# A change to a kernel

A Trainium2 kernel in raw Bass for eight cores. Each change is traced through the code before it is run; then its result is given, and at the end why.

## The inputs

The reference program's inputs, by name, type and shape, before any split over the cores:

~~~text
x: float32 [8, 128, 256]
ctx_2048: float32 [8, 128, 256]
mask_BxS2_bk0: bool [8, 128]
L0_xattn_W_qkv: float32 [768, 256]
L0_xattn_W_o: float32 [256, 256]
L0_xattn_beta_q: float32 []
L0_xattn_beta_k: float32 []
L0_xattn_gate: float32 []
L0_xattn_log_tau: float32 []
L0_ffn_gate_w: float32 [256, 8]
L0_ffn_w1: float32 [8, 256, 128]
L0_ffn_b1: float32 [8, 128]
L0_ffn_w2: float32 [8, 128, 256]
L0_ffn_b2: float32 [8, 256]
L0_ffn_shared_w1: float32 [256, 256]
L0_ffn_shared_b1: float32 [256]
L0_ffn_shared_w2: float32 [256, 256]
L0_ffn_shared_b2: float32 [256]
L1_xattn_Wq: float32 [256, 256]
L1_xattn_Wk: float32 [256, 256]
L1_xattn_Wv: float32 [256, 256]
L1_ffn_gate_w: float32 [8, 256]
L1_ffn_w1: float32 [8, 256, 176]
L1_ffn_w3: float32 [8, 256, 176]
L1_ffn_w2: float32 [8, 176, 256]
L1_ffn_sw1: float32 [256, 352]
L1_ffn_sw3: float32 [256, 352]
L1_ffn_sw2: float32 [352, 256]
L2_ffn_router_w: float32 [64, 256]
L2_ffn_gate_up_proj: float32 [64, 128, 256]
L2_ffn_down_proj: float32 [64, 256, 64]
L2_ffn_shared_gate_w: float32 [64, 256]
L2_ffn_shared_up_w: float32 [64, 256]
L2_ffn_shared_down_w: float32 [256, 64]
L2_ffn_shared_expert_gate_w: float32 [1, 256]
L3_xattn_Wh: float32 [2, 128, 128]
L3_xattn_wg_w: float32 [256, 256]
L3_xattn_wo_w: float32 [256, 256]
L3_xattn_gn_gamma: float32 [256]
L3_xattn_gn_beta: float32 [256]
L3_ffn_w_gate: float32 [256, 8]
L3_ffn_w_gate_up: float32 [8, 256, 256]
L3_ffn_w_down: float32 [8, 128, 256]
L3_ffn_w_sh_gate_up: float32 [256, 1024]
L3_ffn_w_sh_down: float32 [512, 256]
~~~

## The kernel

This version passes the check below. Parts that the changes do not touch are left out, as marked.

~~~python
from contextlib import ExitStack
import concourse.bass as bass
from concourse import mybir
F32 = mybir.dt.float32
F32R = mybir.dt.float32r
U8 = mybir.dt.uint8
ALU = mybir.AluOpType
ACT = mybir.ActivationFunctionType
AX = mybir.AxisListType
P = 128
D = 256
K = D // P
CORES = 8
B = 8
SQ = P // B
T = B * P
LN_EPS = 1e-5
RMS_EPS = 1e-6
GN_EPS = 1e-3
HEADS1 = 32
HD1 = D // HEADS1
G4 = 4 * HD1
GROUPS1 = D // G4
PAIR = 2 * SQ
STEP = 3 * SQ
HALF = HEADS1 // K
TASKS = [(0, 1, True), (1, 1, True), (2, 1, True), (4, 1, False), (3, 1, True), (5, 1, False), (6, 2, False)]
TASK_BANKS = [0, 1, 0, 4, 1, 0, 1]
SORT_TASKS, GAP_TASK, END_TASK = [0, 1, 2], 3, 4
TASKS_AFTER = [[5], [6]]
TURNS_AFTER = [[], [0], [1], [2], [3]]
SUMS_AFTER = {0: (0, 3), 2: (3, 6), 3: (6, 8)}
CLIP = 54
NEG = -3.0e38
class Ffn:
    def __init__(self, experts, unit, shared, gate_rows, top, up, act, widths, shared_last=False):
        self.experts, self.gate_rows, self.top, self.up, self.act = experts, gate_rows, top, up, act
        rows = [(unit, e) for e in range(experts)]
        rows = rows + [(shared, experts)] if shared_last else [(shared, None)] + rows
        edges = [sum(u for u, _ in rows[:i]) for i in range(len(rows) + 1)]
        self.groups, at = [], 0
        for width in widths:
            cut = [(max(a, at), min(b, at + width), e) for a, b, (_, e) in zip(edges, edges[1:], rows)]
            self.groups.append(Group(up, at, width, [(a - at, b - a, e) for a, b, e in cut if b > a]))
            at += width
        assert at == edges[-1]
class Group:
    def __init__(self, up, first, width, segments):
        self.up, self.first, self.width, self.segments = up, first, width, segments
        self.chunks = [(a, min(P, width - a)) for a in range(0, width, P)]
        self.down_at = up * K * width
        self.down_cols = len(self.chunks) * D
        self.cols = self.down_at + self.down_cols
FFN = [
    Ffn(8, 128, 256, 8, 2, 1, ACT.Gelu, [256, 512, 384, 128]),
    Ffn(8, 176, 352, 8, 2, 2, ACT.Silu, [352, 512, 512, 256, 128]),
    Ffn(64, 64, 64, 65, 8, 2, ACT.Silu, [512] * 7 + [384, 192], shared_last=True),
    Ffn(8, 128, 512, 8, 2, 2, ACT.Silu, [512, 512, 384, 128]),
]
GROUPS = [g for f in FFN for g in f.groups]
BASE = [sum(len(f.groups) for f in FFN[:n]) for n in range(len(FFN) + 1)]
MAXW = 512
UPW = max(g.down_at for g in GROUPS)
DOWNW = max(g.down_cols for g in GROUPS)
SPLIT0 = BASE[1]
POOL_SPLIT = [BASE[1], BASE[1] + 1]
UP_SLOTS, DOWN_SLOTS = 3, 4
HIGH_SLOTS = 3
WARM_START = 6
WARM_SUM = [0, 5, 3]
WARM_TURN = [0, 0, 5, 2, 0, 2, 3, 5]
WARM_TURNED = 1
WARM_QUERIES, WARM_WEIGHTS, WARM_GROUP_NORM = 1, 3, 8
WH_AT = 3 * K * D
WHT_AT = WH_AT + K * P
GATE_AT = []
_at = WHT_AT + K * P
for _f in FFN:
    GATE_AT.append(_at)
    _at += K * _f.gate_rows
REST_W = _at
F0_HIDDEN = sum(g.width for g in FFN[0].groups)
EARLY = 2 * K * D + 2 * K * D + F0_HIDDEN + 5 * B * HEADS1
SPLIT_BLOCKS = [2 * n + 1 for n in range(1, len(FFN))]
def program(nc, x_in, ident_in, coef_in, attn0_in, ctx_t, ctx_n, kv_in, rest_in, mask_in, b1_in, b2_in,
            gamma_in, beta_in, decay_in, headmask_in, w_in, out):
    with ExitStack() as ctx:
        def sb(name, shape, dt=F32):
            return ctx.enter_context(nc.sbuf_tensor(name, shape, dt))
        def sem(name):
            return ctx.enter_context(nc.semaphore(name))
        x = sb("x", [P, D])
        xn = sb("xn", [P, D])
        xt = sb("xt", [P, K, P])
        stat, mv = sb("stat", [P, 6]), sb("mv", [P, 2])
        var_eps, rstd, mhalf = sb("var_eps", [P, 1]), sb("rstd", [P, 1]), sb("mhalf", [P, 1])
# ... lines 97 to 99 left out
        def sb_early(name, shape):
            return early.enter_context(nc.sbuf_tensor(name, shape, F32))
# ... lines 102 to 107 left out
        with nc.sbuf_tensor("kf", [P, B, D], F32) as kf:
            pass
        wup_l1 = sb("wup_l1", [P, UPW], F32R)
        with nc.sbuf_tensor("kt", [P, K, T], F32) as kt:
# ... lines 112 to 115 left out
        ct = sb("ct", [P, K, T])
        cn = sb("cn", [P, B, D])
        rest_w = sb("rest_w", [P, REST_W])
# ... lines 119 to 134 left out
        with nc.sbuf_tensor("ksq", [P, B, D], F32) as ksq:
            pass
        v3 = sb("v3", [P, B, D])
# ... lines 138 to 142 left out
        with nc.sbuf_tensor("avn", [P, D], F32) as avn:
# ... lines 144 to 146 left out
        e1 = phase1.enter_context(nc.sbuf_tensor("e1", [P, 4, 512], F32))
        qx = phase1.enter_context(nc.sbuf_tensor("qx", [P, K, B // 2, HALF, 2 * SQ], F32))
# ... lines 149 to 151 left out
        wr, wgam, wbet, yn = sb("wr", [P, D]), sb("wgam", [P, D]), sb("wbet", [P, D]), sb("yn", [P, D])
# ... lines 153 to 157 left out
        ps = ctx.enter_context(nc.psum_tensor("ps", [P, 8, 512], F32))
# ... lines 159 to 175 left out
        v3_ps, v3_ready, diag_zero = sem("v3_ps"), sem("v3_ready"), sem("diag_zero")
# ... lines 177 to 183 left out
        vals_ps, sk_ready, mixed_out = sem("vals_ps"), sem("sk_ready"), [sem("mixed_out0"), sem("mixed_out1")]
# ... lines 185 to 193 left out
        wg_ps, wr_ready, wgb_ready, a_ps, a_ready, at_ps, ad_ready, o3_ps = (sem(n) for n in (
            "wg_ps", "wr_ready", "wgb_ready", "a_ps", "a_ready", "at_ps", "ad_ready", "o3_ps"))
        gn_ready, gnr_ready, y3_ready, y3t_ps = (sem(n) for n in ("gn_ready", "gnr_ready", "y3_ready", "y3t_ps"))
        y3t_ready = [sem("y3t_ready0"), sem("y3t_ready1")]
        def rest(n, k):
            return rest_w[:, (n * K + k) * D:(n * K + k + 1) * D]
        def router(n, k):
            a = GATE_AT[n] + k * FFN[n].gate_rows
            return rest_w[:, a:a + FFN[n].gate_rows]
        def up_parts(g):
            n = GROUPS[g].down_at
            return n // 2, n
        def lows(g):
            return len([i for i in range(SPLIT0, g + 1) if i not in POOL_SPLIT])
        def pool_lows(g):
            return len([i for i in range(SPLIT0, g + 1) if i in POOL_SPLIT])
        def row_spans(group):
            full = sum(P for _, size in group.chunks if size == P)
            spans = [(group.width - full, slice(full, full + P))] if full < group.width else []
            return spans + ([(P, slice(0, full))] if full else [])
        def xt_count(block):
            return block + 1 if block < 4 else block
        def keys(b):
            return slice(b * P, (b + 1) * P)
        def batches(j):
            b, n, _ = TASKS[j]
            return slice(b, b + n)
        def tasks_for(first, end):
            return max(j for j, (b, n, _) in enumerate(TASKS) if b < end and b + n > first) + 1
        def with_values(j):
            return len([t for t in TASKS[:j + 1] if t[2]])
        def own(windows):
            if len(windows.shape) == 3:
                return windows.rearrange("p k (b t) -> p k b t", t=STEP)[:, :, :, 0:SQ]
            return windows.rearrange("p (b t) -> p b t", t=STEP)[:, :, 0:SQ]
        def window(b):
            a = b * STEP - b % 2 * SQ
            return slice(a, a + PAIR)
        def pair(b):
            return slice(b // 2 * PAIR, (b // 2 + 1) * PAIR)
        UNITS = [(c, w) for c in range(K) for w in range(B // 2)]
        def mixed(c, r):
            return (rr[:, c, r, :, :].rearrange("p h (b t) -> p h b t", t=SQ),
                    ps[:, 4 + 2 * c + r, :].rearrange("p (b h t) -> p h b t", b=B, h=4))
        def unit_parts(u):
            return [slice(0, 1), slice(1, 2)] if u + 1 == len(UNITS) else [slice(0, 2)]
        def score_banks(u):
            return 2 * (u % 2)
        GATE_BANK, UP_BANK, HT_BANK, Y_BANK, X_BANK = 0, 2, 4, 6, 7
        Q_BANKS, AV_BANKS, Z_BANKS = [2, 5], [5, 3], [0, 3]
        TOKEN_BANKS = [UP_BANK, X_BANK]
        HEAD_BANKS, TURN_BANKS = [2, 5], [5, 1]
        block_ = ctx.enter_context(nc.Block())
        @block_.sync
        def _(sp):
# ... lines 249 to 252 left out
            for k in range(K):
                sp.dma_start(ct[:, k, :], ctx_t[k * P:(k + 1) * P, :]).then_inc(ld_ct[k], 16)
            for k in range(K):
                sp.dma_start(kv_w[:, k, :], kv_in[:, k * 2 * D:(k + 1) * 2 * D]).then_inc(ld_kv[k], 16)
            sp.dma_start(cn[:, :, :], ctx_n.rearrange("b p d -> p b d")).then_inc(ld_cn, 16)
            sp.dma_start(attn0_w[:, 1, :, :].rearrange("p k d -> p (k d)"), attn0_in[:, K * D:2 * K * D]).then_inc(ld_wo, 16)
            sp.dma_start(rest_w[:, :], rest_in).then_inc(ld_rest, 16)
            def load_up(g):
                n, last = GROUPS[g].down_at, g - UP_SLOTS
                if 0 <= last < SPLIT0:
                    sp.wait_ge(up_ps, last + 1)
                elif last in POOL_SPLIT:
                    sp.wait_ge(wup_rest, pool_lows(last))
                elif last >= SPLIT0:
                    sp.wait_ge(wup_lo, lows(last))
                sp.dma_start(up_ring[:, g % UP_SLOTS, 0:n], w_in[g][:, 0:n]).then_inc(up_loaded[g % UP_SLOTS], 16)
            def load_down(g):
                a, n, last = GROUPS[g].down_at, GROUPS[g].down_cols, g - DOWN_SLOTS
                if last >= 0:
                    sp.wait_ge(dn_ps, last + 1)
                sp.dma_start(down_ring[:, g % DOWN_SLOTS, 0:n], w_in[g][:, a:a + n]).then_inc(down_loaded[g % DOWN_SLOTS], 16)
# ... lines 274 to 296 left out
        SMALL = 16 * 7
        @block_.gpsimd
        def _(pool):
# ... lines 300 to 302 left out
            pool.memset(qd[:, :, :], 0.0).then_inc(diag_zero, 1)
            def power(block):
                pool.wait_ge(mv_ready, block + 1)
                pool.tensor_tensor(rstd[:, :], var_eps[:, :], mhalf[:, :], ALU.pow).then_inc(rstd_ready, 1)
            def key_squares(j):
                pool.wait_ge(kf_ready, j + 1)
                pool.tensor_tensor(ksq[:, batches(j), :], kf[:, batches(j), :], kf[:, batches(j), :], ALU.mult).then_inc(ksq_ready, 1)
# ... lines 310 to 317 left out
            def low_up(g):
                half, n = up_parts(g)
                for p, c in enumerate((slice(0, half), slice(half, n))):
                    pool.wait_ge(wup_hi, 2 * (g - SPLIT0) + 1 + p)
                    last = pool.tensor_tensor(wup_l[g % 2][:, c], up_ring[:, g % UP_SLOTS, c], wup_h[g % HIGH_SLOTS][:, c].bitcast(F32),
                                              ALU.subtract)
                last.then_inc(wup_rest, 1)
# ... lines 325 to 329 left out
            for block in (3, 4, 5, 6):
                power(block)
            pool.wait_ge(wr_ready, 1)
            pool.wait_ge(ld_small, SMALL)
            pool.tensor_tensor(wgam[:, :], wr[:, :], gam[:, :], ALU.mult).then_inc(wgb_ready, 1)
            pool.tensor_tensor(wbet[:, :], wr[:, :], bet[:, :], ALU.mult).then_inc(wgb_ready, 1)
            pool.wait_ge(gn_ready, 1)
            pool.tensor_tensor(rstd[:, :], var_eps[:, :], mhalf[:, :], ALU.pow).then_inc(gnr_ready, 1)
            power(7)
        @block_.tensor
        def _(pe):
            def stay_busy(steps, bank=X_BANK):
                for _ in range(steps):
                    pe.matmul(ps[:, bank, 0:P], spare[:, :], spare[:, :], start=True, stop=True)
            def turn(block):
                stay_busy(WARM_TURN[block], bank=UP_BANK + 1 if block == 2 else X_BANK)
                for k in range(K):
                    half = xn[:, k * P:(k + 1) * P]
                    pe.wait_ge(xn_ready, 2 * block + k + 1)
                    pe.transpose(ps[:, TOKEN_BANKS[k], 0:P], half, ident[:, :]).then_inc(xt_ps[k], 1)
                    if block in SPLIT_BLOCKS:
                        last = pe.transpose(ps[:, HT_BANK, k * P:(k + 1) * P], half, ident[:, :])
                if block in SPLIT_BLOCKS:
                    last.then_inc(xth_ps, 1)
                stay_busy(WARM_TURNED, bank=UP_BANK + 1)
            def tokens(block, k):
                pe.wait_ge(xt_ready[k], xt_count(block))
                return xt[:, k, :]
            def project(dst, w, source):
                for k in range(K):
                    last = pe.matmul(dst, source(k), w(k), start=k == 0, stop=k == K - 1)
                return last
            def own_products(dst, weights, moving, steps, ready=()):
                for k in range(steps):
                    if k:
                        for signal in ready:
                            pe.wait_ge(*signal)
                    for i in range(2):
                        for b in range(i, B, 2):
                            last = pe.matmul(dst(pair(b)), weights(k, window(b)), moving(k, b),
                                             start=i == 0 and k == 0, stop=i == 1 and k == steps - 1)
                return last
            def own_keys(bank, ready=()):
                return own_products(lambda rows: ps[rows, bank, 0:P], lambda k, c: qd[:, k, c],
                                    lambda k, b: ct[:, k, keys(b)], K, ready)
            def own_context(bank):
                return own_products(lambda rows: ps[rows, bank, 0:D], lambda _, c: ed[:, c], lambda _, b: cn[:, b, :], 1)
            def residual(block):
                if block:
                    pe.wait_ge(x_added, block)
                else:
                    pe.wait_ge(ld_x, 16)
                pe.matmul(ps[:, Y_BANK, 0:D], ident[:, :], x[:, :], start=True, stop=False)
# ... lines 383 to 396 left out
            def key_turns(w):
                pe.wait_ge(kf_ready, tasks_for(2 * w, 2 * w + 2))
                if w == 0:
                    pe.wait_ge(gt_ready, 1)
                else:
                    pe.wait_ge(kt_ready, w)
                for k in range(K):
                    for t in range(2):
                        last = pe.transpose(ps[:, X_BANK, (2 * k + t) * P:(2 * k + t + 1) * P],
                                            kf[:, 2 * w + t, k * P:(k + 1) * P], ident[:, :])
                last.then_inc(kt_ps, 1)
# ... lines 408 to 440 left out
            def up(g):
                group, slot = GROUPS[g], g % UP_SLOTS
                if g >= 2:
                    pe.wait_ge(h_ready, g - 1)
                if g < SPLIT0:
                    pe.wait_ge(up_loaded[slot], 16 * (g // UP_SLOTS + 1))
                    project(ps[:, UP_BANK + g % 2, 0:group.width],
                            lambda k: up_ring[:, slot, k * group.width:(k + 1) * group.width], lambda k: xt[:, k, :]).then_inc(up_ps, 1)
                    return
                i = g - SPLIT0
                pe.wait_ge(wup_hi, 2 * i + 2)
                if g in POOL_SPLIT:
                    pe.wait_ge(wup_rest, pool_lows(g))
                else:
                    pe.wait_ge(wup_lo, lows(g))
                high, low = wup_h[g % HIGH_SLOTS], wup_l[g % 2]
                parts = [(k, xt_h, half) for k in range(K) for half in (high, low)] + [(k, xt_l, high) for k in range(K)]
                for m in range(2):
                    dst = ps[:, (GATE_BANK, UP_BANK)[m] + g % 2, 0:group.width]
                    for p, (k, src, half) in enumerate(parts):
                        if g in BASE and m == 0 and src is xt_l:
                            pe.wait_ge(xl_ready, BASE.index(g))
                        a = (m * K + k) * group.width
                        last = pe.matmul(dst, src[:, k, :], half[:, a:a + group.width], start=p == 0, stop=p == len(parts) - 1)
                last.then_inc(up_ps, 1)
            def hidden_turn(g):
                pe.wait_ge(h_ready, g + 1)
                if g >= 2:
                    pe.wait_ge(ht_ready, g - 1)
                for a, size in GROUPS[g].chunks:
                    last = pe.transpose(ps[0:size, HT_BANK + g % 2, a:a + P], hid[:, g % 2, a:a + size], ident[:, :])
                last.then_inc(ht_ps, 1)
            def down(g, first, last_group):
                group, slot = GROUPS[g], g % DOWN_SLOTS
                pe.wait_ge(ht_ready, g + 1)
                pe.wait_ge(down_loaded[slot], 16 * (g // DOWN_SLOTS + 1))
                for c, (a, size) in enumerate(group.chunks):
                    last = pe.matmul(ps[:, Y_BANK, 0:D], ht[0:size, g % 2, a:a + P], down_ring[0:size, slot, c * D:(c + 1) * D],
                                     start=first and c == 0, stop=last_group and c == len(group.chunks) - 1)
                last.then_inc(dn_ps, 1)
            def experts(n):
                f, count, g0 = FFN[n], len(FFN[n].groups), BASE[n]
                if n == 2:
                    pe.wait_ge(v3_ready, 2)
                if n < 3:
                    stay_busy(WARM_SUM[n], bank=GATE_BANK)
                    residual(2 * n + 1)
                if n == 2:
                    pe.wait_ge(v3_ready, 4)
                turn(2 * n + 1)
                if n == 0:
                    pe.wait_ge(ld_rest, 16)
                project(ps[:, HT_BANK + 1, 0:f.gate_rows], lambda k: router(n, k), lambda k: tokens(2 * n + 1, k)).then_inc(lg_ps, 1)
                if n:
                    pe.wait_ge(xh_ready, n)
                for i in range(count + 2):
                    if i < count:
                        up(g0 + i)
                    if 1 <= i <= count:
                        hidden_turn(g0 + i - 1)
                    if n == 0 and i < len(TASKS_AFTER):
                        for j in TASKS_AFTER[i]:
                            keys_values(j)
                    if n == 0 and i == 0:
                        pe.wait_ge(gate_ready, 1)
                        pe.transpose(ps[0:f.experts + 1, X_BANK, 0:P], gates[:, 0:f.experts + 1], ident[:, :]).then_inc(gt_ps, 1)
                    if n == 0 and i == 1:
                        pe.wait_ge(ld_small, SMALL)
                        pe.wait_ge(gt_ready, 1)
                        pe.matmul(ps[:, Y_BANK, 0:D], gt[:, :], b2[:, :], start=False, stop=False)
                    if n == 0 and i < len(TURNS_AFTER):
                        for w in TURNS_AFTER[i]:
                            key_turns(w)
                    if i >= 2:
                        down(g0 + i - 2, n == 3 and i == 2, i == count + 1)
            def attend1():
                pe.wait_ge(kt_ready, B // 2)
                turn(2)
                project(ps[:, 2, 0:D], lambda k: rest(0, k), lambda k: tokens(2, k)).then_inc(q1_ps, 1)
                def values(b):
                    last = project(ps[:, 4 + (b - B // 2) // 2, b % 2 * D:(b % 2 + 1) * D], lambda k: kv_w[:, k, D:2 * D],
                                   lambda k: ct[:, k, keys(b)])
                    if b % 2:
                        last.then_inc(vals_ps, 1)
                for b in range(B // 2, B - 1):
                    values(b)
                stay_busy(WARM_QUERIES)
                pe.wait_ge(qn_ready, 1)
                for k in range(K):
                    last = pe.transpose(ps[:, Y_BANK, k * P:(k + 1) * P], qn[:, k * P:(k + 1) * P], ident[:, :])
                last.then_inc(qnt_ps, 1)
                values(B - 1)
                def scores(u):
                    c, w = UNITS[u]
                    pe.wait_ge(kt_ready, w + 1)
                    pe.wait_ge(qx_ready, u + 1)
                    if u >= 2:
                        pe.wait_ge(sk_ready, u - 1)
                    for t in range(2):
                        last = pe.matmul(ps[:, score_banks(u) + t, 0:HALF * SQ], kt[:, c, keys(2 * w + t)],
                                         qx[:, c, w, :, t * SQ:(t + 1) * SQ], start=True, stop=True)
                    last.then_inc(s1_ps, 1)
                def mix(u):
                    c, w = UNITS[u]
                    if u == 0:
                        pe.wait_ge(vo_ready, B // 2 + 2)
                    if u == len(UNITS) // 2:
                        pe.wait_ge(qx_ready, len(UNITS))
                    for t in range(2):
                        b = 2 * w + t
                        if t < len(unit_parts(u)):
                            pe.wait_ge(e1_ready, u + t + 1)
                        for r in range(2):
                            for s in range(2):
                                a = t * HALF * SQ + (2 * r + s) * 4 * SQ
                                last = pe.matmul(ps[2 * G4 * s:2 * G4 * (s + 1), 4 + 2 * c + r, b * 4 * SQ:(b + 1) * 4 * SQ],
                                                 vo[:, b, 4 * c + 2 * r + s, :], e1[:, u % 4, a:a + 4 * SQ],
                                                 start=True, stop=True)
                    last.then_inc(o1_ps, 1)
                def output_turn(c):
                    for r in range(2):
                        pe.wait_ge(mixed_out[r], c + 1)
                    for h in range(4):
                        for r in range(2):
                            last = pe.transpose(ps[:, 4 + 2 * c + h // 2, (h % 2 * 2 + r) * P:(h % 2 * 2 + r + 1) * P], rr[:, c, r, h, :],
                                                ident[:, :])
                    last.then_inc(rrt_ps, 1)
                for u in range(len(UNITS) + 2):
                    if u < len(UNITS):
                        scores(u)
                    if u >= 2:
                        mix(u - 2)
                output_turn(0)
                output_turn(1)
            def values3(b):
                for h in range(2):
                    at_ = (b % 2) * D + h * P
                    last = pe.matmul(ps[:, b // 2, at_:at_ + P], ct[:, h, keys(b)],
                                     rest_w[:, WH_AT + h * P:WH_AT + (h + 1) * P], start=True, stop=True)
                if b % 2:
                    last.then_inc(v3_ps, 1)
            def attend2():
                for b in range(4):
                    values3(b)
                turn(4)
                pe.wait_ge(qd_ready[0], 2)
                own_keys(4, ready=[(qd_ready[1], 2)]).then_inc(sc_ps, 1)
                for b in range(4, B):
                    values3(b)
                pe.wait_ge(ex_ready, 2)
                pe.transpose(ps[:, 5, 0:P], ex[:, :], ident[:, :]).then_inc(ept_ps, 1)
                stay_busy(WARM_WEIGHTS)
                pe.wait_ge(ed_ready, 2)
                own_context(Y_BANK).then_inc(y_ps, 1)
            def retain():
                for h in range(2):
                    wt = rest_w[:, WHT_AT + h * P:WHT_AT + (h + 1) * P]
                    last = pe.matmul(ps[:, 5, h * P:(h + 1) * P], wt, wt, start=True, stop=True)
                last.then_inc(g3_ps, 1)
                turn(6)
                pe.wait_ge(g3_ready, 1)
                for h in range(2):
                    pe.matmul(ps[:, Z_BANKS[h], 0:P], g3[:, h, :], tokens(6, h), start=True, stop=True).then_inc(z3_ps[h], 1)
                residual(6)
                for h in range(2):
                    pe.wait_ge(qd_ready[h], 3)
                    own_products(lambda rows: ps[rows, HEAD_BANKS[h], 0:P], lambda _, c: qd[:, h, c],
                                 lambda _, b: ct[:, h, keys(b)], 1).then_inc(a_ps, 1)
                for h in range(2):
                    pe.wait_ge(a_ready, h + 1)
                    last = pe.matmul(ps[:, 3, h * SQ:(h + 1) * SQ], a_own[:, h * P:(h + 1) * P], headmask[:, HALF:HALF + SQ],
                                     start=True, stop=True)
                last.then_inc(at_ps, 1)
                project(ps[:, 1, 0:D], lambda k: rest(1, k), lambda k: xt[:, k, :]).then_inc(wg_ps, 1)
                pe.wait_ge(ad_ready, 1)
                pe.wait_ge(v3_ready, 4)
                for h in range(2):
                    cols = slice(h * P, (h + 1) * P)
                    last = own_products(lambda rows: ps[rows, 4, cols], lambda _, c: qd[:, h, c], lambda _, b: v3[:, b, cols], 1)
                last.then_inc(o3_ps, 1)
                stay_busy(WARM_GROUP_NORM)
                for k in range(K):
                    pe.wait_ge(y3_ready, k + 1)
                    pe.transpose(ps[:, TURN_BANKS[k], 0:P], yn[:, k * P:(k + 1) * P], ident[:, :]).then_inc(y3t_ps, 1)
                for k in range(K):
                    pe.wait_ge(y3t_ready[k], 1)
                    last = pe.matmul(ps[:, Y_BANK, 0:D], qt[:, k, :], rest(2, k), start=False, stop=k == K - 1)
                last.then_inc(y_ps, 1)
            attend0()
# ... lines 630 to 637 left out
        def _(act):
            def copy(dst, src):
                return act.activation(dst, src, ACT.Copy)
            def keys_values(j):
                b, n, values = TASKS[j]
                act.wait_ge(kv_ps, j + 1)
                copy(kf[:, batches(j), :].rearrange("p b d -> p (b d)"), ps[:, TASK_BANKS[j], 0:n * D]).then_inc(kf_ready, 1)
                if j == 0:
                    act.wait_ge(const_ready, 3)
                if values:
                    copy(vo[:, b, :, 0:G4], ps[:, TASK_BANKS[j], D:2 * D].rearrange("p (g e) -> p g e", e=G4)).then_inc(vo_ready, 1)
            def key_copy(w):
                act.wait_ge(kt_ps, w + 1)
                copy(kt[:, :, 2 * w * P:2 * (w + 1) * P],
                     ps[:, X_BANK, :].rearrange("p (k t) -> p k t", k=K)).then_inc(kt_ready, 1)
            def mixed_copy(c, r):
                act.wait_ge(o1_ps, 4 * c + 4)
                copy(*mixed(c, r)).then_inc(mixed_out[r], 1)
            def x_copy(block):
                act.wait_ge(xn_ready, 2 * (block + 1))
                copy(x[:, :], ps[:, Y_BANK, 0:D]).then_inc(x_added, 1)
            def table(function):
                act.activation(unused[:, :], rms_eps[:, :], function)
            def weights_out(n):
                act.wait_ge(ept_ps, n)
                if n == 1:
                    act.wait_ge(diag_zero, 2)
                copy(own(ed[:, :]), ps[:, 5, 0:P].rearrange("p (b t) -> p b t", t=SQ)).then_inc(ed_ready, 1)
            def high_up(g):
                half, n = up_parts(g)
                act.wait_ge(up_loaded[g % UP_SLOTS], 16 * (g // UP_SLOTS + 1))
                if g - HIGH_SLOTS >= SPLIT0:
                    act.wait_ge(up_ps, g - HIGH_SLOTS + 1)
                for c in (slice(0, half), slice(half, n)):
                    copy(wup_h[g % HIGH_SLOTS][:, c], up_ring[:, g % UP_SLOTS, c]).then_inc(wup_hi, 1)
            def experts(n):
                f, count, g0 = FFN[n], len(FFN[n].groups), BASE[n]
                if n:
                    act.wait_ge(xth_ps, n)
                    copy(xt_h[:, :, :].rearrange("p k t -> p (k t)"), ps[:, HT_BANK, 0:D]).then_inc(xh_ready, 1)
                if n == 3:
                    x_copy(7)
                act.wait_ge(nlm_ready, n + 1)
                if f.top == 2:
                    act.activation(le[:, 0:f.experts], lg[:, 0:f.experts], ACT.Tanh, bias=nlm[:, :]).then_inc(le_ready, 1)
                else:
                    act.activation(le[:, f.experts:f.gate_rows], lg[:, f.experts:f.gate_rows], ACT.Exp, scale=-1.0)
                    act.activation(le[:, 0:f.experts], lg[:, 0:f.experts], ACT.Exp, bias=nlm[:, :]).then_inc(le_ready, 1)
                    table(f.act)
                for i in range(count + 1):
                    if i < count:
                        g = g0 + i
                        w = GROUPS[g].width
                        if g >= 2:
                            act.wait_ge(h_ready, g - 1)
                        if n == 0:
                            act.wait_ge(z_ready, g + 1)
                            src = zb[:, g % 2, 0:w]
                        else:
                            act.wait_ge(up_ps, g + 1)
                            src = ps[:, GATE_BANK + g % 2, 0:w]
                        scale = rstd[:, :] if n else 1.0
                        act.activation(s_act[:, g % 2, 0:w], src, f.act, scale=scale).then_inc(s_ready, 1)
                    if n == 0 and i < len(TASKS_AFTER):
                        for j in TASKS_AFTER[i]:
                            keys_values(j)
                    if n == 0 and i == 0:
                        act.wait_ge(gt_ps, 1)
                        copy(gt[:, :], ps[0:f.experts + 1, X_BANK, 0:P]).then_inc(gt_ready, 1)
                    if n == 0 and i == count:
                        act.wait_ge(kss_ready, len(SUMS_AFTER))
                        act.activation(k_a[:, :], kss[:, :], ACT.Sqrt, bias=rms_eps[:, :], scale=1.0 / HD1).then_inc(key_roots, 1)
                    if n == 0 and i < len(TURNS_AFTER):
                        for w in TURNS_AFTER[i]:
                            key_copy(w)
                    if i >= 1 and (n or i < count):
                        g = g0 + i - 1
                        group = GROUPS[g]
                        act.wait_ge(ht_ps, g + 1)
                        if g >= 2:
                            act.wait_ge(dn_ps, g - 1)
                        for rows, c in row_spans(group):
                            last = copy(ht[0:rows, g % 2, c], ps[0:rows, HT_BANK + g % 2, c])
                        last.then_inc(ht_ready, 1)
                    if n and i < count - 1 and g0 + i + 3 < len(GROUPS):
                        high_up(g0 + i + 3)
                if n and g0 + count + 2 < len(GROUPS):
                    high_up(g0 + count + 2)
            def first_groups(n):
                high_up(BASE[n])
                high_up(BASE[n] + 1)
# ... lines 729 to 739 left out
            act.wait_ge(avt_ps, 1)
            copy(avt[:, 0, :], ps[:, AV_BANKS[0], 0:P]).then_inc(av_ready[0], 1)
            x_copy(1)
            keys_values(GAP_TASK)
            keys_values(END_TASK)
            experts(0)
            def values(i):
                b = B // 2 + 2 * i
                act.wait_ge(vals_ps, i + 1)
                copy(vo[:, b:b + 2, :, 0:G4].rearrange("p b g e -> p (b g) e"),
                     ps[:, 4 + i, :].rearrange("p (g e) -> p g e", e=G4)).then_inc(vo_ready, 1)
            first_groups(1)
            x_copy(2)
            act.wait_ge(q1_ps, 1)
            act.wait_ge(rstd_ready, 3)
            act.activation(qsq[:, :], ps[:, 2, 0:D], ACT.Square, scale=rstd[:, :]).then_inc(qsq_ready, 1)
            act.wait_ge(qss_ready, 1)
            act.activation(q_r[:, :], qss[:, :], ACT.Sqrt, bias=rms_eps[:, :], scale=1.0 / HD1).then_inc(qrs_ready, 1)
            values(0)
            table(ACT.Exp)
            values(1)
            for u in range(len(UNITS)):
                for i, b in enumerate(unit_parts(u)):
                    c = slice(b.start * HALF * SQ, b.stop * HALF * SQ)
                    act.wait_ge(sk_ready, u + i + 1)
                    act.activation(e1[:, u % 4, c], e1[:, u % 4, c], ACT.Exp, scale=HD1 ** -0.5).then_inc(e1_ready, 1)
                if u == len(UNITS) - 2:
                    mixed_copy(0, 0)
            table(ACT.Silu)
            mixed_copy(1, 0)
            high_up(BASE[1] + 2)
            experts(1)
            def values3(w):
                act.wait_ge(v3_ps, w + 1)
                copy(v3[:, 2 * w:2 * w + 2, :], ps[:, w, :].rearrange("p (b d) -> p b d", b=2)).then_inc(v3_ready, 1)
            x_copy(4)
            values3(0)
            values3(1)
            table(ACT.Exp)
            act.wait_ge(negm_ready, 2)
            act.activation(ex[:, :], sc[:, :], ACT.Exp, bias=negm[:, :], accum_out=esum[:, :]).then_inc(ex_ready, 1)
            weights_out(2)
            values3(2)
            values3(3)
            experts(2)
            act.wait_ge(g3_ps, 1)
            copy(g3[:, :, :].rearrange("p h d -> p (h d)"), ps[:, 5, 0:D]).then_inc(g3_ready, 1)
            x_copy(6)
            act.wait_ge(rstd_ready, 7)
            for h in range(2):
                act.wait_ge(a_ps, h + 1)
                act.activation(a_own[:, h * P:(h + 1) * P], ps[:, HEAD_BANKS[h], 0:P], ACT.Copy, scale=rstd[:, :]).then_inc(a_ready, 1)
            act.wait_ge(wg_ps, 1)
            act.activation(wr[:, :], ps[:, 1, 0:D], ACT.Relu, scale=rstd[:, :]).then_inc(wr_ready, 1)
            act.wait_ge(y3t_ps, 1)
            copy(qt[:, 0, :], ps[:, TURN_BANKS[0], 0:P]).then_inc(y3t_ready[0], 1)
            experts(3)
        @block_.vector
        def _(dve):
            steps = [0]
            def step(instruction):
                instruction.then_inc(dve_step, 1)
                steps[0] += 1
                return steps[0]
            def after(instruction):
                dve.wait_ge(dve_step, step(instruction))
            def moments(src):
                after(dve.bn_stats(stat[:, :], src))
                after(dve.bn_aggr(mv[:, :], stat[:, :]))
            def norm(block):
                done = {1: (y_ps, 1), 2: (dn_ps, BASE[1]), 4: (dn_ps, BASE[2]), 6: (dn_ps, BASE[3]), 7: (y_ps, 3)}
                src = x[:, :]
                if block in done:
                    dve.wait_ge(*done[block])
                    src = ps[:, Y_BANK, 0:D]
                elif block:
                    dve.wait_ge(x_added, block)
                moments(src)
                for k in range(K):
# ... lines 819 to 821 left out
            def diagonal(banks, done, count):
                for k in range(K):
                    dve.wait_ge(done[k], count)
                    dve.tensor_copy(own(qd[:, k, :]), ps[:, banks[k], 0:P].rearrange("p (b t) -> p b t", t=SQ)).then_inc(
                        qd_ready[k], 1)
            def turned(block):
                for k in range(K):
                    dve.wait_ge(xt_ps[k], block + 1)
                    dve.tensor_copy(xt[:, k, :], ps[:, TOKEN_BANKS[k], 0:P]).then_inc(xt_ready[k], 1)
            def key_squares(first, end):
                dve.wait_ge(ksq_ready, tasks_for(first, end))
                dve.tensor_reduce(kss[:, first * HEADS1:end * HEADS1], ksq[:, first:end, :].rearrange("p b (n d) -> p (b n) d", d=HD1),
                                  AX.X, ALU.add).then_inc(kss_ready, 1)
            def reciprocal_roots(half):
                c = slice(half * B * HEADS1 // 2, (half + 1) * B * HEADS1 // 2)
                step(dve.reciprocal(k_y[:, c], k_a[:, c]))
# ... lines 838 to 934 left out
            def low_up(g, parts=(0, 1)):
                half, n = up_parts(g)
                if g - 2 >= SPLIT0:
                    dve.wait_ge(up_ps, g - 1)
                for p in parts:
                    c = (slice(0, half), slice(half, n))[p]
                    dve.wait_ge(wup_hi, 2 * (g - SPLIT0) + 1 + p)
                    last = dve.tensor_tensor(wup_l[g % 2][:, c], up_ring[:, g % UP_SLOTS, c], wup_h[g % HIGH_SLOTS][:, c].bitcast(F32),
                                             ALU.subtract)
                if parts[-1] == 1:
                    last.then_inc(wup_lo, 1)
            def experts(n):
                count, g0 = len(FFN[n].groups), BASE[n]
                norm(2 * n + 1)
                turned(2 * n + 1)
                if n:
                    dve.wait_ge(xh_ready, n)
                    for k in range(K):
                        dve.wait_ge(xt_ready[k], xt_count(2 * n + 1))
                    dve.tensor_tensor(xt_l[:, :, :].rearrange("p k t -> p (k t)"), xt[:, :, :].rearrange("p k t -> p (k t)"),
                                      xt_h[:, :, :].rearrange("p k t -> p (k t)").bitcast(F32), ALU.subtract).then_inc(xl_ready, 1)
                route(n)
                if n == 0:
                    dve.wait_ge(ld_small, SMALL)
                    at_ = 0
                    for i in range(count + 1):
                        if i:
                            hidden(n, g0 + i - 1)
                        if i < count:
                            g, w = g0 + i, GROUPS[g0 + i].width
                            dve.wait_ge(up_ps, g + 1)
                            if g >= 2:
                                dve.wait_ge(s_ready, g - 1)
                            dve.scalar_tensor_tensor(zb[:, g % 2, 0:w], ps[:, UP_BANK + g % 2, 0:w], rstd[:, :], b1[:, at_:at_ + w],
                                                     ALU.mult, ALU.add).then_inc(z_ready, 1)
                            at_ += w
                        if i in SUMS_AFTER:
                            key_squares(*SUMS_AFTER[i])
                    dve.wait_ge(kss_ready, len(SUMS_AFTER))
                    step(dve.tensor_scalar(k_h[:, :], kss[:, :], -0.5 / HD1, -0.5 * RMS_EPS, ALU.mult, ALU.add))
                    g = g0 + count - 1
                    dve.wait_ge(ht_ps, g + 1)
                    dve.wait_ge(dn_ps, g - 1)
                    dve.wait_ge(ht_ready, g)
                    for rows, c in row_spans(GROUPS[g]):
                        last = dve.tensor_copy(ht[0:rows, g % 2, c], ps[0:rows, HT_BANK + g % 2, c])
                    last.then_inc(ht_ready, 1)
                    dve.wait_ge(key_roots, 1)
                    reciprocal_roots(0)
                else:
                    for i in range(count):
                        hidden(n, g0 + i)
                        if i + 2 < count:
                            low_up(g0 + i + 2)
                        elif g0 + count < len(GROUPS):
                            low_up(g0 + count, parts=[i + 2 - count])
                if n == 3:
                    dve.wait_ge(dn_ps, g0 + count)
                    dve.wait_ge(x_added, 7)
                    dve.tensor_tensor(x[:, :], ps[:, Y_BANK, 0:D], x[:, :], ALU.add).then_inc(x_added, 1)
            def attend1():
# ... lines 996 to 1016 left out
                def queries(u):
                    c, w = UNITS[u]
                    a = c * P + 2 * w * SQ
                    dve.tensor_tensor(qx[:, c, w, :, :], ps[:, Y_BANK, a:a + 2 * SQ].unsqueeze(1).broadcast_to([P, HALF, 2 * SQ]),
                                      headmask[:, 0:HALF].unsqueeze(2).broadcast_to([P, HALF, 2 * SQ]), ALU.mult).then_inc(qx_ready, 1)
                def scaled(u):
                    c, w = UNITS[u]
                    dve.wait_ge(dve_step, normed)
                    dve.wait_ge(s1_ps, u + 1)
                    if u >= 4:
                        dve.wait_ge(o1_ps, u - 3)
                    norms = k_y[:, 2 * w * HEADS1:2 * (w + 1) * HEADS1].rearrange("p (b n) -> p b n", b=2)[:, :, c * HALF:(c + 1) * HALF]
                    dst = e1[:, u % 4, :].rearrange("p (b n t) -> p b n t", b=2, t=SQ)
                    src = ps[:, score_banks(u):score_banks(u) + 2, 0:2 * P].rearrange("p b (n t) -> p b n t", t=SQ)
                    for b in unit_parts(u):
                        dve.tensor_tensor(dst[:, b], src[:, b], norms[:, b].unsqueeze(3).broadcast_to([P, b.stop - b.start, HALF, SQ]),
                                          ALU.mult).then_inc(sk_ready, 1)
                def mixed_copy(c, r):
                    dve.wait_ge(o1_ps, 4 * c + 4)
                    dve.tensor_copy(*mixed(c, r)).then_inc(mixed_out[r], 1)
# ... lines 1037 to 1049 left out
                    def heads(s):
                        parts = ps[:, 4 + 2 * c:6 + 2 * c, :].rearrange("p m n -> p (m n)")[:, s * G4:]
                        return bass.AP(tensor=parts.tensor, offset=parts.offset,
                                       ap=[list(parts.ap[0]), [2 * G4, 4], [4 * 2 * G4 + HD1, 4], [1, HD1]])
# ... lines 1054 to 1063 left out
            def attend2():
                after(dve.tensor_copy(maskf[:, :], masku[:, :]))
                step(dve.tensor_scalar(maskb[:, :], maskf[:, :], -1.0, 1e30, ALU.add, ALU.mult))
                after(dve.tensor_reduce(valid[:, :], maskf[:, :], AX.X, ALU.max))
                norm(4)
                diagonal(TOKEN_BANKS, xt_ps, 5)
                low_up(BASE[2] + 1, parts=[0])
                dve.wait_ge(rstd_ready, 5)
                after(dve.tensor_scalar(rstd_s[:, :], rstd[:, :], D ** -0.5, None, ALU.mult))
                dve.wait_ge(sc_ps, 2)
                after(dve.scalar_tensor_tensor(ps[:, 4, P:2 * P], ps[:, 4, 0:P], rstd_s[:, :], maskf[:, :], ALU.mult, ALU.mult))
                after(dve.tensor_tensor(sc[:, :], ps[:, 4, P:2 * P], maskb[:, :], ALU.add))
                dve.tensor_reduce(negm[:, :], sc[:, :], AX.X, ALU.max, negate=True).then_inc(negm_ready, 1)
                low_up(BASE[2] + 1, parts=[1])
                dve.wait_ge(ex_ready, 2)
                after(dve.reciprocal(rsum[:, :], esum[:, :]))
                after(dve.tensor_scalar(rsum[:, :], rsum[:, :], valid[:, :], None, ALU.mult))
                dve.wait_ge(y_ps, 2)
                dve.wait_ge(x_added, 4)
                dve.scalar_tensor_tensor(x[:, :], ps[:, Y_BANK, 0:D], rsum[:, :], x[:, :], ALU.mult, ALU.add).then_inc(x_added, 1)
            def retain():
# ... lines 1085 to 1100 left out
                for k in range(K):
                    c = slice(k * P, (k + 1) * P)
                    dve.scalar_tensor_tensor(yn[:, c], yn[:, c], rstd[:, :], wbet[:, c], ALU.mult, ALU.add).then_inc(y3_ready, 1)
                dve.wait_ge(y3t_ps, 2)
                dve.tensor_copy(qt[:, 1, :], ps[:, TURN_BANKS[1], 0:P]).then_inc(y3t_ready[1], 1)
# ... lines 1106 to 1115 left out
def halves(m):
    import numpy as np
    return np.concatenate([m[k * P:(k + 1) * P] for k in range(K)], axis=1)
def pack(firsts, second):
    import numpy as np
    width = second.shape[0]
    rows = -(-width // P) * P
    second = np.concatenate([second, np.zeros((rows - width, D), np.float32)], axis=0)
    return np.concatenate([halves(m) for m in firsts] + [second[r:r + P] for r in range(0, rows, P)], axis=1)
def decay_table():
    import numpy as np
    gam = 1.0 - 2.0 ** (-5.0 - np.arange(2, dtype=np.float64))
    s, t = np.arange(P)[:, None], np.arange(P)[None, :]
    d = np.where(t <= s, gam[:, None, None] ** (t - s), 0.0)
    d = d / np.sqrt(d.sum(axis=-1))[:, None, :] / np.sqrt(float(P))
    return np.ascontiguousarray(d.transpose(1, 0, 2).astype(np.float32))
def kernel(**inputs):
# ... lines 1133 to 1137 left out
    def units(w):
        return w.transpose(1, 0, 2).reshape(w.shape[1], -1)
# ... lines 1140 to 1144 left out
    rest = cat([halves(m) for m in (a["L1_xattn_Wq"].T, a["L3_xattn_wg_w"], a["L3_xattn_wo_w"])] +
               [wh[h] for h in range(2)] + [wh[h].T for h in range(2)] + [halves(g) for g in gates], axis=1)
# ... lines 1147 to 1182 left out
    ap = {k: nc.dram_tensor(k, v.shape, mybir.dt.from_np(v.dtype), kind="ExternalInput").ap() for k, v in maps[0].items()}
    ws = [ap.pop(f"w{n}_in") for n in range(len(w))]
    out = nc.dram_tensor("y_out", (P, D), F32, kind="ExternalOutput").ap()
# ... lines 1186 to 1189 left out
~~~

## The check

Each version is built for the chip and then run in the instruction-level simulator with its race detector on. The run must end, and the outputs must be finite and agree with the reference within bounds. A version can fail by a data race, a semaphore race, a deadlock, NaN or inf, wrong values, a read of memory that it has not written, or a refusal by the build. The simulator fills memory that was never written with NaN and refuses most reads of bytes that still belong to an earlier tile.

## Change 1, to the kernel above

~~~diff
--- before.py
+++ after.py
@@ -67,10 +67,10 @@
 UP_SLOTS, DOWN_SLOTS = 3, 4
 HIGH_SLOTS = 3
 WARM_START = 6
-WARM_SUM = [0, 5, 3]
-WARM_TURN = [0, 0, 5, 2, 0, 2, 3, 5]
+WARM_SUM = [0, 1, 3]
+WARM_TURN = [0, 0, 5, 0, 5, 2, 3, 5]
 WARM_TURNED = 1
-WARM_QUERIES, WARM_WEIGHTS, WARM_GROUP_NORM = 1, 3, 8
+WARM_QUERIES, WARM_SCORES, WARM_WEIGHTS, WARM_GROUP_NORM = 1, 8, 3, 8
 WH_AT = 3 * K * D
 WHT_AT = WH_AT + K * P
 GATE_AT = []
@@ -480,13 +480,9 @@
                 last.then_inc(dn_ps, 1)
             def experts(n):
                 f, count, g0 = FFN[n], len(FFN[n].groups), BASE[n]
-                if n == 2:
-                    pe.wait_ge(v3_ready, 2)
                 if n < 3:
                     stay_busy(WARM_SUM[n], bank=GATE_BANK)
                     residual(2 * n + 1)
-                if n == 2:
-                    pe.wait_ge(v3_ready, 4)
                 turn(2 * n + 1)
                 if n == 0:
                     pe.wait_ge(ld_rest, 16)
@@ -494,6 +490,8 @@
                 if n:
                     pe.wait_ge(xh_ready, n)
                 for i in range(count + 2):
+                    if n == 1 and i < 2:
+                        pe.wait_ge(v3_ready, 2 * i + 2)
                     if i < count:
                         up(g0 + i)
                     if 1 <= i <= count:
@@ -513,6 +511,13 @@
                             key_turns(w)
                     if i >= 2:
                         down(g0 + i - 2, n == 3 and i == 2, i == count + 1)
+            def values3(b):
+                for h in range(2):
+                    at_ = (b % 2) * D + h * P
+                    last = pe.matmul(ps[:, b // 2, at_:at_ + P], ct[:, h, keys(b)],
+                                     rest_w[:, WH_AT + h * P:WH_AT + (h + 1) * P], start=True, stop=True)
+                if b % 2:
+                    last.then_inc(v3_ps, 1)
             def attend1():
                 pe.wait_ge(kt_ready, B // 2)
                 turn(2)
@@ -570,23 +575,18 @@
                         scores(u)
                     if u >= 2:
                         mix(u - 2)
+                pe.wait_ge(sk_ready, len(UNITS) + 1)
+                for b in (0, 1, 4, 5):
+                    values3(b)
                 output_turn(0)
                 output_turn(1)
-            def values3(b):
-                for h in range(2):
-                    at_ = (b % 2) * D + h * P
-                    last = pe.matmul(ps[:, b // 2, at_:at_ + P], ct[:, h, keys(b)],
-                                     rest_w[:, WH_AT + h * P:WH_AT + (h + 1) * P], start=True, stop=True)
-                if b % 2:
-                    last.then_inc(v3_ps, 1)
+                for b in (2, 3, 6, 7):
+                    values3(b)
             def attend2():
-                for b in range(4):
-                    values3(b)
                 turn(4)
                 pe.wait_ge(qd_ready[0], 2)
                 own_keys(4, ready=[(qd_ready[1], 2)]).then_inc(sc_ps, 1)
-                for b in range(4, B):
-                    values3(b)
+                stay_busy(WARM_SCORES)
                 pe.wait_ge(ex_ready, 2)
                 pe.transpose(ps[:, 5, 0:P], ex[:, :], ident[:, :]).then_inc(ept_ps, 1)
                 stay_busy(WARM_WEIGHTS)
@@ -601,6 +601,7 @@
                 pe.wait_ge(g3_ready, 1)
                 for h in range(2):
                     pe.matmul(ps[:, Z_BANKS[h], 0:P], g3[:, h, :], tokens(6, h), start=True, stop=True).then_inc(z3_ps[h], 1)
+                project(ps[:, 1, 0:D], lambda k: rest(1, k), lambda k: xt[:, k, :]).then_inc(wg_ps, 1)
                 residual(6)
                 for h in range(2):
                     pe.wait_ge(qd_ready[h], 3)
@@ -611,7 +612,6 @@
                     last = pe.matmul(ps[:, 3, h * SQ:(h + 1) * SQ], a_own[:, h * P:(h + 1) * P], headmask[:, HALF:HALF + SQ],
                                      start=True, stop=True)
                 last.then_inc(at_ps, 1)
-                project(ps[:, 1, 0:D], lambda k: rest(1, k), lambda k: xt[:, k, :]).then_inc(wg_ps, 1)
                 pe.wait_ge(ad_ready, 1)
                 pe.wait_ge(v3_ready, 4)
                 for h in range(2):
@@ -670,11 +670,19 @@
                     act.wait_ge(up_ps, g - HIGH_SLOTS + 1)
                 for c in (slice(0, half), slice(half, n)):
                     copy(wup_h[g % HIGH_SLOTS][:, c], up_ring[:, g % UP_SLOTS, c]).then_inc(wup_hi, 1)
+            V3_ORDER = [0, 2, 1, 3]
+            def values3(i):
+                w = V3_ORDER[i]
+                act.wait_ge(v3_ps, i + 1)
+                copy(v3[:, 2 * w:2 * w + 2, :], ps[:, w, :].rearrange("p (b d) -> p b d", b=2)).then_inc(v3_ready, 1)
             def experts(n):
                 f, count, g0 = FFN[n], len(FFN[n].groups), BASE[n]
                 if n:
                     act.wait_ge(xth_ps, n)
                     copy(xt_h[:, :, :].rearrange("p k t -> p (k t)"), ps[:, HT_BANK, 0:D]).then_inc(xh_ready, 1)
+                if n == 1:
+                    values3(2)
+                    values3(3)
                 if n == 3:
                     x_copy(7)
                 act.wait_ge(nlm_ready, n + 1)
@@ -765,32 +773,27 @@
                     act.activation(e1[:, u % 4, c], e1[:, u % 4, c], ACT.Exp, scale=HD1 ** -0.5).then_inc(e1_ready, 1)
                 if u == len(UNITS) - 2:
                     mixed_copy(0, 0)
+            mixed_copy(1, 0)
+            values3(0)
+            values3(1)
             table(ACT.Silu)
-            mixed_copy(1, 0)
             high_up(BASE[1] + 2)
             experts(1)
-            def values3(w):
-                act.wait_ge(v3_ps, w + 1)
-                copy(v3[:, 2 * w:2 * w + 2, :], ps[:, w, :].rearrange("p (b d) -> p b d", b=2)).then_inc(v3_ready, 1)
             x_copy(4)
-            values3(0)
-            values3(1)
             table(ACT.Exp)
             act.wait_ge(negm_ready, 2)
             act.activation(ex[:, :], sc[:, :], ACT.Exp, bias=negm[:, :], accum_out=esum[:, :]).then_inc(ex_ready, 1)
             weights_out(2)
-            values3(2)
-            values3(3)
             experts(2)
             act.wait_ge(g3_ps, 1)
             copy(g3[:, :, :].rearrange("p h d -> p (h d)"), ps[:, 5, 0:D]).then_inc(g3_ready, 1)
             x_copy(6)
             act.wait_ge(rstd_ready, 7)
+            act.wait_ge(wg_ps, 1)
+            act.activation(wr[:, :], ps[:, 1, 0:D], ACT.Relu, scale=rstd[:, :]).then_inc(wr_ready, 1)
             for h in range(2):
                 act.wait_ge(a_ps, h + 1)
                 act.activation(a_own[:, h * P:(h + 1) * P], ps[:, HEAD_BANKS[h], 0:P], ACT.Copy, scale=rstd[:, :]).then_inc(a_ready, 1)
-            act.wait_ge(wg_ps, 1)
-            act.activation(wr[:, :], ps[:, 1, 0:D], ACT.Relu, scale=rstd[:, :]).then_inc(wr_ready, 1)
             act.wait_ge(y3t_ps, 1)
             copy(qt[:, 0, :], ps[:, TURN_BANKS[0], 0:P]).then_inc(y3t_ready[0], 1)
             experts(3)
~~~

### Trace

1. The diff, hunk by hunk.
   - Constants: `WARM_SUM[1]` 5→1, `WARM_TURN[3]` 2→0, `WARM_TURN[4]` 0→5, new `WARM_SCORES = 8`.
   - PE `experts`: the `n == 2` waits `v3_ready` 2 (before `stay_busy`) and 4 (before `turn`) go. For `n == 1`, waits of 2 and 4 appear inside the group loop, at i = 0 and i = 1.
   - PE `values3` moves above `attend1`. It is called there for b 0,1,4,5, then `output_turn(0)` and `output_turn(1)`, then b 2,3,6,7 (banks 0, 2, 1, 3; semaphore `v3_ps`).
   - PE `attend2`: the `values3` calls go and `stay_busy(WARM_SCORES)` on bank 7 arrives.
   - PE `retain`: the `wg_ps` projection into bank 1 moves ahead of `residual(6)`.
   - ACT: `values3` takes `V3_ORDER`. Items 0 and 1 run after `mixed_copy(1, 0)`; items 2 and 3 run in `experts(1)` after the `xt_h` copy. The `table(ACT.Silu)` call moves. The `wr` activation moves ahead of the `a_own` ones.

2. First use of the banks in `attend1`. `UNITS` has 8 entries; `score_banks` gives banks 0,1 for u = 6 and 2,3 for u = 7. `scaled` increments `sk_ready` once per unit for u = 0..6 and twice for u = 7, 9 in all. The new `pe.wait_ge(sk_ready, len(UNITS) + 1)` waits for 9, so DVE has finished reading all four score banks before `values3(0)` writes bank 0. This closes.

3. Order of `v3_ps`. PE increments it after b = 1, 5, 3, 7, that is after banks 0, 2, 1, 3. ACT waits for i + 1 and copies `V3_ORDER[i]` = 0, 2, 1, 3. The counts match the banks.

4. Destination `v3`. It is declared after `ksq` is released, with the same shape, so it may take the bytes of `ksq`. The last printed reader of `ksq` is DVE `key_squares`, which increments `kss_ready`; ACT waits `kss_ready` 3 in `experts(0)`, before any `values3`. The operands `ct` and `rest_w` are resident: PE waited `ld_rest` in `experts(0)`. This closes.

5. Can PE overwrite a value bank before ACT has copied it? The PE order after `attend1` is `experts(1)`: `stay_busy(WARM_SUM[n], bank=GATE_BANK)`, `residual(3)`, `turn(3)`, the router, then the loop with the first `v3_ready` wait. Part of the list of top-level calls is left out, but `attend1` and `experts` themselves are printed where this matters.
   - `stay_busy(1, bank=0)` writes `ps[:, 0, 0:P]`. ACT `values3(0)` reads all of bank 0 after `mixed_copy(1, 0)`.
   - The last PE waits before that matmul are `mixed_out[r]` ≥ 2 in `output_turn(1)`. ACT's second `mixed_out[0]` increment comes from `mixed_copy(1, 0)`, which precedes `values3(0)` on ACT's queue. It says nothing about that copy having completed.
   - So no wait orders the copy of bank 0 before the matmul. PE still has eight transposes and eight matmuls between, so the copy may win in time; that is not an ordering.

6. `turn(3)` goes further. `WARM_TURN[3]` is 0, so no leading matmul. Transpose k = 0 writes `TOKEN_BANKS[0]` = `UP_BANK` = bank 2, columns 0:128, after `xn_ready` 7. Bank 2 holds batches 4 and 5, read by ACT `values3(1)`. The writer of `xn_ready` is in the partly left-out `norm`; its printed part waits on `x_added`, whose third increment is in code left out. That pairing is therefore not settled by the printed lines.

7. The end of `turn(3)` needs no left-out line. Block 3 is in `SPLIT_BLOCKS` = [3, 5, 7], so PE does `last.then_inc(xth_ps, 1)` and then `stay_busy(WARM_TURNED, bank=UP_BANK + 1)`: one matmul with `start=True` into `ps[:, 3, 0:P]`.
   - Bank 3 holds batches 6 and 7, written by `values3(6)` and `values3(7)`.
   - Its only copy is ACT `values3(3)`, called in `experts(1)` after `act.wait_ge(xth_ps, n)` with n = 1, after the copy into `xt_h`, and after `values3(2)`.
   - ACT therefore starts its `xt_h` copy when the transposes finish, while PE's next instruction, with no wait, overwrites bank 3. ACT then has two copies (256 and 512 columns) before it reads bank 3.
   - The Trainium skill's TensorE page says matmuls start and complete in program order, so this matmul follows the `xth_ps` transposes closely. ACT's wait on `xth_ps` covers the transposes only; the matmul has no increment that ACT waits on before reading bank 3.
   - The write and the read are unordered, in the same bank and quadrants. The PSUM page says such an overlap is a collision, and even without overlap in time the first 128 columns of bank 3 would hold products of `spare`, the first half of batch 6's values.

8. Do the new loop waits cover this? At i = 0, `v3_ready` ≥ 2 guards `up(BASE[1])` into banks 0 and 2; at i = 1, `v3_ready` ≥ 4 guards banks 1 and 3. They protect `up` only, and they come after both `stay_busy` calls and `turn(3)`. In the old code the corresponding waits stood before `stay_busy` and before `turn(5)`.

9. Deadlock? PE waits `v3_ready` 4 at i = 1. ACT reaches items 2 and 3 once `xth_ps` is 1 and `v3_ps` is 4, both incremented earlier by PE. `lg_ps` also precedes. No cycle.

10. `attend2`. `stay_busy(5)` in `turn(4)` writes bank 7, last read by DVE `turned(3)`, which PE waited for through `xt_ready[1]` in `tokens(3, 1)`. `stay_busy(WARM_SCORES)` writes bank 7 after `own_keys` waited `qd_ready[1]` 2, the increment on DVE's copy out of bank 7. Both close. Removing the `n == 2` waits loses nothing, since all four copies precede ACT's `experts(1)` groups.

11. `retain`. The projection into bank 1 reads `xt` after `tokens(6, h)` waited for both halves. ACT waits `wg_ps` before `wr`, and PE no longer needs `a_ready` first, so there is no cycle. Bank 1 is next written by transpose k = 1 of `yn`; it waits `y3_ready`, and DVE's `yn` step uses `wbet`, which Pool makes from `wr`. This looks closed.

12. Weighing. The bank 3 pair in step 7 is unordered on every schedule and lies on the main path; the bank 0 pair in step 5 is unordered as well and met earlier in PE's program. Wrong values in `v3` would follow, but the race detector should report the accesses first. The forecast is a data race in PSUM, between the warm-up matmuls of `experts(1)` and ACT's copies of the value banks.

Verdict before the run: it fails with a data race (chance of passing: 3 in 100).

### Result

The version failed with a data race.

~~~text
PsumBankConflict: PSUM bank conflict (core 0): PE WRITE(ps) and the earlier Activation READ(ps) both use PSUM bank 0, partitions 0-31, and nothing orders them: the earlier instruction is Activation instruction #54 and engine PE is only synchronized with Activation instructions through #53.
Prior Instruction I-1314 : ACT Activation wait:S[v3_ps]>=1 out=[dt.float32@v3_set:[[2048, 128], [1, 512]]] in=[dt.float32@ps_set:[[4096, 128], [1, 512]], 0, 1, 0] func=ActivationFunctionType.Copy  update:S[v3_ready]++1
Current Instruction I-563 :  PE Matmult out=[dt.float32@ps_set:[[4096, 128], [1, 128]]] in=[dt.float32@spare_set:[[128, 128], [1, 128]], dt.float32@spare_set:[[128, 128], [1, 128]]] start_tensor_calc=True stop_tensor_calc=True tile_size=(128, 128) tile_position=(0, 0) 
  Fil
~~~

## Trying a fix

Step 5 found this fault: I-563 is the `stay_busy` matmul of `experts(1)` in bank 0, I-1314 (Activation #54) the unordered `values3(0)` copy; PE knows ACT only through #53. The message ends at "Fil". Step 7's bank 3 pair needs mending too. Waiting for `v3_ready` 2 before the first matmul covers banks 0 and 2, and the trailing one needs bank 0: waiting for 4 there would deadlock on `xth_ps`.

~~~diff
--- before.py
+++ after.py
@@ -352,5 +352,5 @@
                 if block in SPLIT_BLOCKS:
                     last.then_inc(xth_ps, 1)
-                stay_busy(WARM_TURNED, bank=UP_BANK + 1)
+                stay_busy(WARM_TURNED, bank=GATE_BANK if block == 3 else UP_BANK + 1)
             def tokens(block, k):
                 pe.wait_ge(xt_ready[k], xt_count(block))
@@ -482,4 +482,6 @@
                 f, count, g0 = FFN[n], len(FFN[n].groups), BASE[n]
                 if n < 3:
+                    if n == 1:
+                        pe.wait_ge(v3_ready, 2)
                     stay_busy(WARM_SUM[n], bank=GATE_BANK)
                     residual(2 * n + 1)
@@ -491,6 +493,6 @@
                     pe.wait_ge(xh_ready, n)
                 for i in range(count + 2):
-                    if n == 1 and i < 2:
-                        pe.wait_ge(v3_ready, 2 * i + 2)
+                    if n == 1 and i == 1:
+                        pe.wait_ge(v3_ready, 4)
                     if i < count:
                         up(g0 + i)
~~~

With `v3_ready` at 2, the copies of banks 0 and 2 precede both warm-up matmuls and the transpose into bank 2. Banks 1 and 3 stay untouched until `v3_ready` 4 at i = 1. ACT reaches the first two copies without anything from `experts(1)`, so the earlier wait closes no cycle. The remaining risk is a hidden conflict in left-out DVE lines or in the reordered `retain`; the printed waits there look sufficient. Chance of passing: 88 in 100.

The patched version passed the check.

The run confirms that the patched order passes; the patched version was not run on a chip. It cures the reported pair. The bank 3 hunk was not tested alone. "needs bank 0: waiting for 4 there would deadlock on `xth_ps`" is false: a wait between that increment and the trailing matmul closes no cycle, only one before the transposes does. Given up: `residual(3)` overlapping the first two copies.

## Why change 1 failed

The deciding rule comes from the code and the message: a write to a bank that another engine reads in the same quadrants must be ordered behind the read itself, for example by the read's own increment or that of a later compute instruction of its engine. Before the change the value products came after `experts(1)`, and `experts(2)` waited `v3_ready` 2 before `stay_busy`.

A chip can be harmed: the Trainium skill's PSUM page says an overlapping TensorE write and ScalarE read in one bank and quadrant collide. Their overlap in time is not run.

The trace in hindsight. Step 5 decided the case, and its count of eight transposes and eight matmuls recounts correctly. Step 7's bank 3 pair is a second real gap by the printed code, though the run stopped before it; the patched version warms bank 0 after block 3 instead. Step 6 left bank 2 open because of left-out lines. The run does not settle that, but the patched version closes it with `v3_ready` 2, now before `stay_busy` and `turn(3)`. Step 11's "looks closed" leans on the partly left-out `retain`. Step 12's "would follow" for wrong values is not run; step 5 itself allows the bank 0 copy to win.

To carry over. When PSUM products and their evacuation move to an earlier phase, list every later writer of those banks up to the new wait, warm-up matmuls included, and check that each stands behind the copy, for example through the increment of the copy itself or of a later compute instruction of its engine.
